# A change to a kernel

A Trainium2 kernel in raw Bass. Each change is traced through the code before it is run; then its result is given, and at the end why.

## The inputs

From the reference program:

~~~python
kernel_name = 'mk_decoder_preln_d1_seqx_r4_0f9587'
~~~

The reference program's inputs, by name, type and shape:

~~~text
x: float32 [4, 512, 512]
ctx_512: float32 [4, 512, 128]
L0_attn_wq_w: float32 [512, 512]
L0_attn_wq_b: float32 [512]
L0_attn_wk_w: float32 [512, 128]
L0_attn_wk_b: float32 [128]
L0_attn_wv_w: float32 [512, 128]
L0_attn_wv_b: float32 [128]
L0_attn_o_w: float32 [512, 512]
L0_attn_o_b: float32 [512]
L0_xattn_W: float32 [1, 256]
L0_xattn_b: float32 [1]
L0_ffn_gate_w: float32 [8, 512]
L0_ffn_w1: float32 [8, 512, 704]
L0_ffn_w2: float32 [8, 352, 512]
L0_ffn_sw1: float32 [352, 512]
L0_ffn_sw2: float32 [352, 512]
L0_ffn_sw3: float32 [512, 352]
~~~

## The kernel

This version passes the check below. Parts that the changes do not touch are left out, as marked.

~~~python
from contextlib import ExitStack
import concourse.bass as bass
from concourse import mybir
F32 = mybir.dt.float32
F16 = mybir.dt.float16
BF16 = mybir.dt.bfloat16
I32 = mybir.dt.int32
U32 = mybir.dt.uint32
ALU = mybir.AluOpType
ACT = mybir.ActivationFunctionType
AX = mybir.AxisListType
B, T, D = 4, 512, 512
P = 128
NT = T // P
KC = D // P
HEADS, KVH, DK = 16, 4, 32
REP = HEADS // KVH
CTX = 128
NE, FF = 8, 352
TOK = B * T
# ... lines 21 to 23 left out
FCH = [(0, 128), (128, 128), (256, 96)]
W1N = KC * 2 * FF
W2N = len(FCH) * D
WN = 2 * (W1N + W2N)
WSCALE = 256.0
# ... lines 29 to 34 left out
SLAB = 3
# ... lines 36 to 42 left out
OUT_BANK = [5, 7, 5, 7]
ROW_BANK = [0, 2, 6]
XT_BANK = [6, 7, 0, 1]
NQKV = D + 2 * P
# ... lines 47 to 50 left out
class Chain:
    def __init__(self, eng, sem, base=0):
        self.eng, self.sem, self.base, self.n = eng, sem, base, 0
    def link(self, ins, carrier=None):
        self.n += 1
        ins.then_inc(self.sem, 1)
        if carrier is None:
            self.eng.wait_ge(self.sem, self.base + self.n)
        else:
            wait_apart(self.eng, self.sem, self.base + self.n, carrier)
def decoder_kernel(nc, x, ctx, wq, wk, wv, bqk, bv, wo, bo, wi, wj, b_x, gate, w1, w2, cosT, sinT,
                   out, h3d, xsd, x3d, disp, yd):
# ... lines 63 to 66 left out
    with ExitStack() as stack:
        def sb(name, shape, dt):
            return stack.enter_context(nc.sbuf_tensor(name, shape, dt))
        def sem(name):
            return stack.enter_context(nc.semaphore(name))
        W = sb("W", [P, (NE + 1) * WN], F16)
        ident = sb("ident", [P, P], F32)
        stage = sb("stage", [P, W1N + W2N], F32)
        arena = sb("arena", [P, ARENA], F32)
        used = {"w": SLAB * WN // 2, "a": 0}
        Wf = W[:, :].bitcast(F32)
        def take(where, n):
            o = used[where]
            used[where] = o + n
            assert used[where] <= ((NE + 1) * WN // 2 if where == "w" else ARENA), (where, used)
            return (Wf if where == "w" else arena)[:, o:o + n]
        def take16(where, n):
            return take(where, n // 2).bitcast(F16)
        wstage = stage[:, 0:KC * NQKV].rearrange("p (k n) -> p k n", k=KC)
        stats = take("w", NT * 6).rearrange("p (t s) -> p t s", t=NT)
        mv = take("w", NT * 2).rearrange("p (t s) -> p t s", t=NT)
        stats2 = take("w", NT * 6).rearrange("p (t s) -> p t s", t=NT)
        mv2 = take("w", NT * 2).rearrange("p (t s) -> p t s", t=NT)
        nw = take("w", 16).rearrange("p (k t) -> p k t", k=4)
        nw2 = take("w", 16).rearrange("p (k t) -> p k t", k=4)
        sib = take("w", 4)
        lnA = take("w", 4)
        lnB = take("w", 4)
        bx_sb = take("w", 2)
        xb = take("w", NT * D).rearrange("p (t d) -> p t d", t=NT)
        xparts = take("w", KC * T)
        xhi = xparts[:, 0:KC * T // 2].bitcast(F16).rearrange("p (k t) -> p k t", k=KC)
        xlo = xparts[:, KC * T // 2:].bitcast(F16).rearrange("p (k t) -> p k t", k=KC)
# ... lines 100 to 102 left out
        wo_hi = take16("w", KC * D).rearrange("p (k n) -> p k n", k=KC)
        wo_lo = take16("w", KC * D).rearrange("p (k n) -> p k n", k=KC)
        pT = take("w", 4 * 2 * T).rearrange("p (s h q) -> p s h q", s=4, h=2)
        cos_sb = take("w", T)
        sin_sb = take("w", T)
        th = take("w", NT * T).rearrange("p (t m) -> p t m", t=NT)
        wo_stage = th
        Qst = take16("w", HEADS * T).rearrange("p (h t) -> p h t", h=HEADS)
        qk_hi = take16("w", 5 * T).rearrange("p (c t) -> p c t", c=5)
        qk_lo = take16("w", 5 * T).rearrange("p (c t) -> p c t", c=5)
        ctx_sb = take("w", NT * CTX).rearrange("p (t d) -> p t d", t=NT)
        ctxT = take("w", T)
        bo_sb = take("w", D)
        bv_sb = take("w", P)
        wj_sb = take("w", P)
        V = take("w", NT * P).rearrange("p (t d) -> p t d", t=NT)
        ones32 = take("w", DK)
        mk = take("w", P // 2).bitcast(BF16)
        identb = take("w", P // 2).bitcast(BF16)
# ... lines 122 to 128 stand in the diff
        t1 = take("a", 2 * T).rearrange("p (s t) -> p s t", s=2)
        sh = take("a", T)
        rot = take("a", T)
        recip = rot
        Vn = sh.rearrange("p (t d) -> p t d", t=NT)
        zero = take("a", D)
        nm_hi = take16("a", T)
        nm_lo = take16("a", T)
        ps = stack.enter_context(nc.psum_tensor("ps", [P, 8, 512], F32))
        consts_ok = sem("consts_ok")
        zero_ok = sem("zero_ok")
# ... lines 140 to 146 left out
        stage_in = [sem("stage_in_w1"), sem("stage_in_w2")]
# ... lines 148 to 151 left out
        st_out = sem("st_out")
# ... lines 153 to 172 left out
        p_ok = sem("p_ok")
        mask_ok = sem("mask_ok")
        pv_ok = sem("pv_ok")
        oT_ok = sem("oT_ok")
        oTp_ok = sem("oTp_ok")
        wo_in = sem("wo_in")
        wo_hi_ok = sem("wo_hi_ok")
        wo_ok = sem("wo_ok")
        xrb_ok = sem("xrb_ok")
        op_ps = sem("op_ps")
        x2_ok = sem("x2_ok")
# ... lines 184 to 190 stand in the diff
        rc_ok = sem("rc_ok")
        ch_ln = sem("ch_ln")
        ch_rope = sem("ch_rope")
        vc_ok = sem("vc_ok")
        ch_op = sem("ch_op")
        b_in = [sem(f"b_in{i}") for i in range(2)]
        x3_in = [sem(f"x3_in{i}") for i in range(2)]
        y_out = [sem(f"y_out{i}") for i in range(2)]
        bt_ps = sem("bt_ps")
        bhi_ok = sem("bhi_ok")
        blo_ok = sem("blo_ok")
# ... lines 202 to 240 left out
        bx = takeb(2 * D).rearrange("p (s d) -> p s d", s=2)
        yb = takeb(2 * D).rearrange("p (s d) -> p s d", s=2)
        x3b = takeb(2 * D).rearrange("p (s d) -> p s d", s=2)
# ... lines 244 to 254 left out
        assert ub["o"] <= 2 * NT * D
        ub["o"] = 2 * NT * D
        bhi = takeb(D).bitcast(F16).rearrange("p (s k t) -> p s k t", s=2, k=KC)
        blo = takeb(D).bitcast(F16).rearrange("p (s k t) -> p s k t", s=2, k=KC)
# ... lines 259 to 279 left out
        rows16 = Wf[:, (NE - 1) * WN // 2:(NE - 1) * WN // 2 + TT * D].rearrange("p (t d) -> p t d", t=TT)
        fb0 = WN // 2
        gd = Wf[:, fb0:fb0 + 4 * D].rearrange("p (s c d) -> p s c d", s=2, c=2)
        ge = Wf[:, fb0 + 4 * D:fb0 + 8 * D].rearrange("p (s c d) -> p s c d", s=2, c=2)
        fin = stage[:, 4 * D:6 * D].rearrange("p (s d) -> p s d", s=2)
        xs = stage[:, 6 * D:8 * D].rearrange("p (s d) -> p s d", s=2)
        def static(v):
            return isinstance(v, int)
        def w_cols(off, o, n, rows_=P):
            return W[0:rows_, off + o:off + o + n] if static(off) else W[0:rows_, bass.ds(off + o, n)]
        def dram_rows(t_, base, n=P):
            return t_[base:base + n, :] if static(base) else t_[bass.ds(base, n), :]
# ... lines 292 to 299 left out
                    step(j * 2 + 5, 1, j + 2)
            for i in range(first + 2 * loops, n + 2):
                step(i, (i + base) % 2, i // 2)
        def batches(eng, stage_fn):
            stage_fn(0)
            with eng.Fori(1, B - 2) as b:
                stage_fn(b)
            stage_fn(B - 2)
            stage_fn(B - 1)
        def has(b, ahead):
            return not static(b) or 0 <= b + ahead < B
# ... lines 311 to 316 stand in the diff
            def load_x(b):
                sp.wait_ge(xt_ok, b * NT)
                sp.dma_start(xb, dram_rows(x_rows, b * T, T).rearrange("(t p) d -> p t d", p=P)).then_inc(x_in, 16)
            def load_ctx(b):
                sp.wait_ge(ctxT_ps, b)
                sp.dma_start(ctx_sb, dram_rows(ctx_rows, b * T, T).rearrange("(t p) d -> p t d", p=P))\
                    .then_inc(ctx_ld, 16)
            def load_stacks(b):
                sp.wait_ge(pair_ok, 2 * PAIRS * b)
                sp.wait_ge(rope_ok, 5 * b + 1)
                for c in range(KVH):
                    k_hi, k_lo = qk_hi[32 * c:32 * c + 32, 4, :], qk_lo[32 * c:32 * c + 32, 4, :]
                    for at, src in ((0, k_hi), (32, k_hi), (64, k_lo)):
                        sp.dma_start(Kst[at:at + 32, c, :], src).then_inc(kst_in, 16)
                sp.wait_ge(rope_ok, 5 * b + 5)
                for r in range(REP):
                    q_hi, q_lo = qk_hi[32 * r:32 * r + 32, 0:4, :], qk_lo[32 * r:32 * r + 32, 0:4, :]
                    for at, src in ((0, q_hi), (32, q_lo), (64, q_hi)):
                        sp.dma_start(Qst[at:at + 32, r:HEADS:REP, :], src).then_inc(qst_in, 16)
            def load_negmax(b):
                sp.wait_ge(nmhi_ok, b + 1)
                sp.wait_ge(nmlo_ok, b + 1)
# ... lines 339 to 353 stand in the diff
            for dst, src in ((bqk_sb[:, 0:5], bqk), (cos_sb, cosT), (sin_sb, sinT), (bv_sb, bv), (wj_sb, wj),
                             (wi_sb[:, 0:1], wi), (bx_sb[:, 0:1], b_x), (bo_sb, bo)):
                sp.dma_start(dst, src).then_inc(par_in, 16)
            sp.dma_start(wo_stage, wo.rearrange("(k p) n -> p k n", p=P)).then_inc(wo_in, 16)
            load_ctx(0)
            load_x(1)
            load_stacks(0)
            sp.wait_ge(zero_ok, 1)
            with sp.Fori(0, RT) as i:
                sp.dma_start(disp[bass.ds(i * P, P), :], zero).then_inc(zeroed, 16)
            def batch(b):
                load_negmax(b)
# ... lines 366 to 376 stand in the diff
            sp.dma_start(g_f, gate.rearrange("(k p) e -> p k e", p=P)).then_inc(g_in, 16)
            def load_rows(b):
                sp.dma_start(rows16[:, b * NT:(b + 1) * NT, :],
# ... lines 380 to 386 stand in the diff
                fb = base - TT
                first = 0 if mode == "shared" else ST
                src, src0 = (disp, 0) if mode == "routed" else (h3d, first * P)
                dst, dst0 = {"shared": (xsd, 0), "routed": (yd, 0), "final": (out_rows, first * P)}[mode]
                def load(i, slot, src=src, src0=src0):
                    if not (static(i) and i + fb < 2):
                        sp.wait_ge(bt_ps, i + (base - 1))
                    sp.dma_start(bx[:, slot, :], dram_rows(src, i * P + src0)).then_inc(b_in[slot], 16)
                def step(i, k, h):
                    if not static(i) or i + 2 < n:
                        load(i + 2, k)
                    elif mode == "routed" and i < n:
                        load(i + 2, k, h3d, (ST - n) * P)
                    if not static(i) or i >= 2:
                        sp.wait_ge(y_ok, i + (fb - 1))
                        sp.dma_start(dram_rows(dst, i * P + (dst0 - 2 * P)), yb[:, k, :]).then_inc(y_out[k], 16)
# ... lines 403 to 406 left out
                    if mode != "routed" and i < n:
                        sp.dma_start(x3b[:, i % 2, :], x3d[(first + i) * P:(first + i + 1) * P, :])\
# ... lines 409 to 411 left out
                    if mode == "shared":
                        for u in units_at[i]:
                            load_half(2 + u)
                def load_half(u):
                    if u < 2 * (NE + 1 - SLAB):
                        sp.wait_ge(wlo_ok, 2 * SLAB + u - 1)
                        s, half = SLAB + u // 2, u % 2
                        o, _, cols, r = halves[half]
                        sp.dma_start(stage[:, o:o + cols].rearrange("p (k n) -> p k n", n=r),
                                     (w1, w2)[half][s].rearrange("(k p) n -> p k n", p=P)).then_inc(stage_sp[half], 16)
# ... lines 422 to 424 left out
                if mode == "shared":
                    load_rows(B - 1)
# ... lines 427 to 438 left out
        def _(pool):
# ... lines 440 to 450 left out
            def rope_cos(b):
                for k in range(5):
                    pool.wait_ge(qb_ok, 5 * b + k + 1)
                    pool.wait_ge(rope_ok, 5 * b + max(0, k - 1))
                    pool.tensor_tensor(t1[:, k % 2, :], qb[:, k % 2, :], cos_sb, ALU.mult).then_inc(t1_ok, 1)
            def add_bias(b):
                pool.wait_ge(xr_in, 16 * b + 16)
                for t in range(NT):
                    pool.tensor_tensor(xr[:, t, :], xr[:, t, :], bo_sb, ALU.add).then_inc(xrb_ok, 1)
            def select(b):
                for u in range(PAIRS):
                    wait_apart(pool, p_ok, PAIRS * b + u + 1, pool_waits)
# ... lines 463 to 494 stand in the diff
            pool.memset(on_b, 1.0).then_inc(bconst, 1)
            pool.wait_ge(pz, 3)
            pool.affine_select(out=lt_b, in_=lt_b, compare_op=ALU.is_gt, fill=0.0, base=0,
                               pattern=[[1, P]], channel_multiplier=-1).then_inc(bconst, 1)
            for dst, pattern in ((iota8, [[0, TT], [1, NE]]), (it128, [[0, NE], [P, 16]]), (itile, [[1, RT], [0, NE]])):
                pool.iota(dst, pattern=pattern, base=0, channel_multiplier=0,
                          allow_small_or_imprecise_dtypes=True).then_inc(bconst, 1)
            pool.wait_ge(zeroed, 16 * RT)
            pool.wait_ge(route_ok, 1)
            for t in range(TT):
                if t % NT == 0:
                    pool.wait_ge(row_in[t // NT], 16)
                for c in range(2):
                    pool.indirect_dma_start(disp[:, :], bass.IndirectOffsetOnAxis(ap=slot_i[:, c, t:t + 1], axis=0),
# ... lines 509 to 512 left out
            for t in range(ST):
# ... lines 514 to 516 left out
                for c in range(2):
                    pool.indirect_dma_start(gd[:, t % 2, c, :], None, yd[:, :],
                                            bass.IndirectOffsetOnAxis(ap=slot_i[:, c, ST + t:ST + t + 1], axis=0))\
                        .then_inc(gd_in[t % 2], 16)
                for c in range(2):
                    pool.indirect_dma_start(ge[:, t % 2, c, :], None, yd[:, :],
                                            bass.IndirectOffsetOnAxis(ap=slot_i[:, c, t:t + 1], axis=0))\
                        .then_inc(ge_in[t % 2], 16)
        @block.scalar
        def _(a):
            def project(b):
                a.wait_ge(proj_ok, 7 * b)
                for t in range(NT):
                    a.wait_ge(xt_ok, NT * b + t + 1)
                    a.activation(xhi[:, :, t * P:(t + 1) * P],
                                 ps[:, XT_BANK[t], :].rearrange("p (k t) -> p k t", k=KC), ACT.Copy).then_inc(xhi_ok, 1)
                if static(b) and b == 0:
                    a.wait_ge(par_in, 16 * NPAR)
                for k in range(5):
                    a.wait_ge(proj_ok, 7 * b + k + 1)
                    a.wait_ge(rope_ok, 5 * b + max(0, k - 1))
                    a.activation(qb[:, k % 2, :], ps[:, PROJ_BANK[k], :], ACT.Identity,
                                 bias=bqk_sb[:, CHUNK[k]:CHUNK[k] + 1], scale=1.0 / WSCALE).then_inc(qb_ok, 1)
            def context(b):
                a.wait_ge(ctxT_ps, b + 1)
                a.activation(ctxT, ps[:, 4, :], ACT.Copy).then_inc(ctxT_ok, 1)
                a.wait_ge(sj_ps, b + 1)
                a.wait_ge(sib_ok, b + 1)
                a.wait_ge(x3_ok, NT * b)
                if static(b) and b == 0:
                    a.wait_ge(wo_ok, 1)
                for t in range(NT):
                    a.activation(th[:, t, :], ps[:, 4, :], ACT.Tanh, bias=sib[:, t:t + 1], scale=0.5).then_inc(th_ok, 1)
            def negmax(b):
                a.wait_ge(mt_ps, b + 1)
                a.wait_ge(nm_in, 32 * b)
                a.activation(nm_hi[0:HEADS, :], ps[0:HEADS, 5, :], ACT.Copy, scale=-1.0).then_inc(nmhi_ok, 1)
            def exps(b):
                for u in range(PAIRS):
                    n = T - P * (u // 2 % NT)
                    a.wait_ge(pair_ok, PAIRS * (2 * b + 1) + u + 1) if static(b) else \
                        a.wait_ge(pair_ok, b * (2 * PAIRS) + (PAIRS + u + 1))
                    if not static(b) or PAIRS * b + u >= 4:
                        if static(b) or u >= 4:
                            a.wait_ge(pv_ok, PAIRS * b + (u - 3))
                        else:
                            a.wait_ge(pv_ok, PAIRS * b)
                    a.activation(pT[:, u % 4, :, 0:n], ps[:, 2 * (u % 2):2 * (u % 2) + 2, 0:n], ACT.Exp, scale=SC)\
                        .then_inc(p_ok, 1)
            def high_part(s, half):
                o, dst, n, _ = halves[half]
                if static(s) and s > SLAB:
                    a.wait_ge(stage_sp[half], (s - SLAB) * 16)
                    if s >= NE - 1:
                        a.wait_ge(sc_out[0], 32 * first_rows)
                    if s == NE:
                        a.wait_ge(sc_out[1], 32 * (TT - first_rows))
# ... lines 574 to 583 stand in the diff
            project(0)
            def copy_values(b):
                a.wait_ge(v_ok, 2 * b + 2)
                a.wait_ge(pv_ok, PAIRS * b)
                a.activation(V, Vn, ACT.Copy).then_inc(vc_ok, 1)
            copy_values(0)
            a.wait_ge(wo_in, 16)
            a.activation(wo_hi, wo_stage, ACT.Copy, scale=WSCALE).then_inc(wo_hi_ok, 1)
            def batch(b):
                negmax(b)
                if has(b, 1):
                    project(b + 1)
                exps(b)
                context(b)
                if has(b, 1):
# ... lines 599 to 605 stand in the diff
                    a.wait_ge(bt_ps, i + 1)
                    if not static(i) or i >= 2:
                        a.wait_ge(lg_ps, i - 1)
                    a.activation(bhi[:, k, :, :], ps[:, 6 * k, :].rearrange("p (k t) -> p k t", k=KC), ACT.Copy)\
                        .then_inc(bhi_ok, 1)
                step(0, 0)
                step(1, 1)
                with a.Fori(1, TT // 2) as j:
                    step(j * 2, 0)
                    step(j * 2 + 1, 1)
            def tiles(base, n, mode):
                fb = base - TT
                def hi_part(i, k):
                    a.wait_ge(bt_ps, i + (base + 1))
                    if static(i) and i + fb < 2:
# ... lines 621 to 623 left out
                    a.activation(bhi[:, k, :, :], ps[:, 0, :].rearrange("p (k t) -> p k t", k=KC), ACT.Copy)\
                        .then_inc(bhi_ok, 1)
                def step(i, k, h):
                    if not static(i) or i < n:
                        a.wait_ge(up_ps, i + (fb + 1))
                        if not static(i) or i + fb >= 2:
                            a.wait_ge(act_ok, i + (fb - 1))
                        a.activation(sil[:, k, :], ps[:, 1 + 2 * k, 0:FF], ACT.Silu, scale=1.0 / WSCALE)\
                            .then_inc(silu_ok, 1)
                    if not static(i) or i + 1 < n:
                        hi_part(i + 1, 1 - k)
                    if not static(i) or 1 <= i <= n:
                        a.wait_ge(at_ps, i + fb)
                        if not static(i) or i + fb >= 3:
                            a.wait_ge(dn_ps, i + (fb - 2))
                        a.activation(ahi[:, 1 - k, :, :], ps[:, 5, 0:3 * P].rearrange("p (k t) -> p k t", k=3), ACT.Copy)\
                            .then_inc(ahi_ok, 1)
                    if mode == "routed" and (not static(i) or i >= 2):
                        a.wait_ge(dn_ps, i + (fb - 1))
                        a.wait_ge(y_out[k], h * 16 + (fb // 2 - 1) * 16)
                        a.activation(yb[:, k, :], ps[:, 6, :], ACT.Copy, scale=1.0 / WSCALE).then_inc(y_ok, 1)
# ... lines 645 to 653 left out
            a.wait_ge(st_out, 16 * 2 * NT * B)
# ... lines 655 to 658 left out
        def _(v):
            def newton(ch, mv_, nw_):
                var, half, tmp, y = (nw_[:, i, :] for i in range(4))
                ch.link(v.tensor_scalar(var, mv_[:, :, 1], EPS, None, ALU.add))
                ch.link(v.tensor_scalar(tmp.bitcast(I32), var.bitcast(I32), 1, None, ALU.arith_shift_right))
                ch.link(v.tensor_scalar(half, var, -0.5, None, ALU.mult))
                ch.link(v.tensor_scalar(y.bitcast(I32), tmp.bitcast(I32), -1, MAGIC, ALU.mult, ALU.add))
                for _ in range(3):
                    ch.link(v.tensor_tensor(tmp, y, y, ALU.mult))
                    ch.link(v.tensor_tensor(tmp, tmp, half, ALU.mult))
                    ch.link(v.scalar_tensor_tensor(out=y, in0=tmp, scalar=1.5, in1=y, op0=ALU.add, op1=ALU.mult))
            def norm_stats(ch, src, st, mv_):
                for t in range(NT):
                    ins = v.bn_stats(st[:, t, :], src[:, t, :])
                ch.link(ins, v_waits)
                for t in range(NT):
                    ins = v.bn_aggr(mv_[:, t, :], st[:, t, :])
                ch.link(ins)
            def x_chain(b):
                return Chain(v, ch_ln, b * N_LN)
            def x_stats(b, ch):
                v.wait_ge(x_in, 16 * b + 16)
                norm_stats(ch, xb, stats, mv)
            def x_divide():
                for t in range(NT):
                    v.tensor_scalar(xb[:, t, :], xb[:, t, :], mv[:, t, 0:1], nw[:, 3, t:t + 1], ALU.subtract,
                                    ALU.mult).then_inc(xn_ok, 1)
# ... lines 686 to 690 left out
            def low_parts_of_rows(b):
                for t in range(NT):
                    v.wait_ge(xhi_ok, NT * b + t + 1)
                    v.tensor_tensor(xlo[:, :, t * P:(t + 1) * P],
                                    ps[:, XT_BANK[t], :].rearrange("p (k t) -> p k t", k=KC),
                                    xhi[:, :, t * P:(t + 1) * P], ALU.subtract).then_inc(xlo_ok, 1)
            def rotate(b):
# ... lines 698 to 701 left out
                for k in range(6):
# ... lines 703 to 705 left out
                    if k >= 1:
                        c = CHUNK[k - 1]
                        v.tensor_tensor(qk_lo[:, c, :], rot, qk_hi[:, c, :], ALU.subtract).then_inc(rope_ok, 1)
                    if k < 5:
                        ch.link(exchange)
                        ch.link(v.tensor_tensor(sh, sh, sin_sb, ALU.mult))
# ... lines 712 to 717 left out
            def values(b):
                for half in range(2):
                    v.wait_ge(proj_ok, 7 * b + 6 + half)
                    for i in range(2):
                        ins = v.scalar_tensor_tensor(out=Vn[:, 2 * half + i, :],
                                                     in0=ps[:, V_BANK[half], i * P:(i + 1) * P], scalar=1.0 / WSCALE,
                                                     in1=bv_sb, op0=ALU.mult, op1=ALU.add)
                    ins.then_inc(v_ok, 1)
            def maxima(b):
# ... lines 727 to 735 left out
                v.scalar_tensor_tensor(out=nm_lo[0:HEADS, :], in0=ps[0:HEADS, 5, :], scalar=-1.0,
                                       in1=nm_hi[0:HEADS, :], op0=ALU.mult, op1=ALU.subtract).then_inc(nmlo_ok, 1)
            def normalise(b, c):
                v.wait_ge(pv_ok, PAIRS * b + (8 * c + 8))
                v.wait_ge(oTp_ok, KVH * b + c)
                rc0 = 2 * c + 1
                v.reciprocal(recip, ps[:, GROUP_BANK[c] + 1, :]).then_inc(rc_ok, 1)
                v.wait_ge(rc_ok, b * (2 * KVH) + rc0)
                v.tensor_tensor(recip, ps[:, GROUP_BANK[c], :], recip, ALU.mult).then_inc(oT_ok, 1)
                v.wait_ge(oT_ok, KVH * b + (c + 1))
                v.tensor_copy(oT_hi[:, c, :], recip).then_inc(rc_ok, 1)
                v.wait_ge(rc_ok, b * (2 * KVH) + (rc0 + 1))
                v.tensor_tensor(oT_lo[:, c, :], recip, oT_hi[:, c, :], ALU.subtract).then_inc(oTp_ok, 1)
            def context(b):
                v.wait_ge(si_ps, b + 1)
# ... lines 751 to 785 stand in the diff
                o, dst, n, _ = halves[half]
                v.wait_ge(whi_ok, s * 2 + (half + 1))
                v.scalar_tensor_tensor(out=w_cols(s * WN, dst + n, n), in0=stage[:, o:o + n], scalar=WSCALE,
                                       in1=w_cols(s * WN, dst, n), op0=ALU.mult, op1=ALU.subtract).then_inc(wlo_ok, 1)
            v.memset(Kst[96:98, :, :], 1.0).then_inc(kones_ok, 1)
            norm_x(0)
            low_parts_of_rows(0)
            v.wait_ge(wqkv_hi_ok, 1)
            v.scalar_tensor_tensor(out=wqkv_lo.rearrange("p k n -> p (k n)"), in0=stage[:, 0:KC * NQKV], scalar=WSCALE,
                                   in1=wqkv_hi.rearrange("p k n -> p (k n)"), op0=ALU.mult,
                                   op1=ALU.subtract).then_inc(wqkv_ok, 1)
# ... lines 797 to 801 left out
            v.scalar_tensor_tensor(out=wo_lo, in0=wo_stage, scalar=WSCALE, in1=wo_hi, op0=ALU.mult,
                                   op1=ALU.subtract).then_inc(wo_ok, 1)
            def batch(b):
                maxima(b)
                if has(b, 1):
                    low_parts_of_rows(b + 1)
                    rotate(b + 1)
                    values(b + 1)
                ch = after_chain(b - 1) if has(b, -1) else None
                if ch:
                    x2_stats(b - 1, ch)
                normalise(b, 0)
# ... lines 814 to 832 stand in the diff
                add_output(b, 3)
            batches(v, batch)
            rch = Chain(v, r_dve)
            v.wait_ge(g_in, 16)
            rch.link(v.tensor_scalar(g_f, g_f, WSCALE, None, ALU.mult))
            v.memset(ps[96:P, 5, 2 * P:3 * P], 0.0).then_inc(g_ok, 1)
            rch.link(v.tensor_copy(g_hi, g_f))
            v.tensor_tensor(g_lo, g_f, g_hi, ALU.subtract).then_inc(g_ok, 1)
            def route_tiles(first, last):
                def lo_part(i, k):
                    v.wait_ge(bhi_ok, i + 1)
                    v.tensor_tensor(blo[:, k, :, :], ps[:, 6 * k, :].rearrange("p (k t) -> p k t", k=KC), bhi[:, k, :, :],
                                    ALU.subtract).then_inc(blo_ok, 1)
                def take_logits(i, k):
                    v.wait_ge(lg_ps, i + 1)
                    v.tensor_scalar(LG[:, i, :], ps[:, 7 - 2 * k, 0:NE], 1.0 / WSCALE, None, ALU.mult).then_inc(lg_ok, 1)
# ... lines 849 to 854 left out
            ch = after_chain(B - 1)
            route_tiles(0, NT)
            x2_stats(B - 1, ch)
            route_tiles(NT, 2 * NT)
            form_x3(B - 1, ch)
            route_tiles(2 * NT, 3 * NT)
            x3_stats(B - 1, ch)
            form_h3(B - 1, ch)
            route_tiles(3 * NT, TT)
            def best_two():
# ... lines 865 to 872 left out
                v.tensor_tensor(EX, srt, srt[:, :, 0:1].to_broadcast([P, TT, NE]), ALU.subtract).then_inc(diff_ok, 1)
# ... lines 874 to 892 left out
            def place_pairs():
                rch.link(v.tensor_tensor(cmt, itile, nte[:, 2:3, :].to_broadcast([P, RT, NE]), ALU.is_ge))
                rch.link(v.tensor_reduce(toff_f[:, 0:RT], cmt, AX.X, ALU.add))
                rch.link(v.tensor_scalar(toff_f[:, 0:RT], toff_f[:, 0:RT], float(NE - 1), float(WN), ALU.min, ALU.mult))
                v.tensor_scalar(toff[:, 0:RT], toff_f[:, 0:RT], float(WN), None, ALU.add).then_inc(table_ok, 1)
                rch.link(v.tensor_tensor(nte[:, 3, :], nte[:, 2, :], nte[:, 1, :], ALU.subtract))
                rch.link(v.tensor_scalar(nte[:, 3, :], nte[:, 3, :], float(P), None, ALU.mult))
                rch.link(v.tensor_tensor(R, ps[:, 7, 0:TT * NE].rearrange("p (t e) -> p t e", t=TT), pre, ALU.add))
                rch.link(v.tensor_tensor(R, R, nte[:, 3:4, :].to_broadcast([P, TT, NE]), ALU.add))
                for c, one_hot in ((0, M1), (1, M2)):
                    rch.link(v.tensor_tensor(one_hot, one_hot, R, ALU.mult))
                    rch.link(v.tensor_reduce(slot_f[:, c, :], one_hot, AX.X, ALU.add))
                v.tensor_copy(slot_i, slot_f).then_inc(route_ok, 1)
            def weigh_pairs():
# ... lines 907 to 909 left out
                for c in range(2):
                    rch.link(v.tensor_tensor(zs[:, 2 + c, :], EX[:, :, c], zs[:, 1, :], ALU.mult))
# ... lines 912 to 914 left out
                for c in range(2):
                    rch.link(v.tensor_tensor(w12[:, c, :], zs[:, 2 + c, :], zs[:, 1, :], ALU.mult))
            def tiles(base, n, mode):
                fb = base - TT
                def lo_part(i, k):
                    v.wait_ge(bhi_ok, i + (base + 1))
                    v.tensor_tensor(blo[:, k, :, :], ps[:, 0, :].rearrange("p (k t) -> p k t", k=KC), bhi[:, k, :, :],
                                    ALU.subtract).then_inc(blo_ok, 1)
                def add_rows(acc, rows, t, k):
                    nonlocal added
                    for c in range(2):
                        ins = v.scalar_tensor_tensor(out=acc, in0=rows[:, k, c, :], scalar=w12[:, c, t:t + 1], in1=acc,
                                                     op0=ALU.mult, op1=ALU.add)
# ... lines 928 to 933 left out
                def step(i, k, h):
                    if not static(i) or i < n:
                        v.wait_ge(silu_ok, i + (fb + 1))
                        if not static(i) or i + fb >= 2:
                            v.wait_ge(at_ps, i + (fb - 1))
                        v.scalar_tensor_tensor(out=act[:, k, :], in0=ps[:, 2 + 2 * k, 0:FF], scalar=1.0 / WSCALE,
                                               in1=sil[:, k, :], op0=ALU.mult, op1=ALU.mult).then_inc(act_ok, 1)
                    if not static(i) or i + 1 < n:
                        lo_part(i + 1, 1 - k)
                    if not static(i) or 1 <= i <= n:
                        v.wait_ge(ahi_ok, i + fb)
                        v.tensor_tensor(alo[:, 1 - k, :, :], ps[:, 5, 0:3 * P].rearrange("p (k t) -> p k t", k=3),
                                        ahi[:, 1 - k, :, :], ALU.subtract).then_inc(alo_ok, 1)
# ... lines 947 to 959 left out
                    if mode != "routed" and i >= 2:
# ... lines 961 to 965 left out
                        v.scalar_tensor_tensor(out=yb[:, k, :], in0=ps[:, 6, :], scalar=1.0 / WSCALE, in1=x3b[:, s, :],
                                               op0=ALU.mult, op1=ALU.add).then_inc(y_ok, 1)
                    if mode == "shared":
# ... lines 969 to 972 left out
                        for u in units_at[i]:
                            low_part(SLAB + u // 2, u % 2)
# ... lines 975 to 979 left out
            v.wait_ge(st_out, 16 * 2 * NT * B)
# ... lines 981 to 984 left out
        def _(pe):
            def project(b):
# ... lines 987 to 995 left out
                if static(b) and b == 0:
                    pe.wait_ge(wqkv_hi_ok, 1)
                terms = ((wqkv_hi, xhi), (wqkv_hi, xlo), (wqkv_lo, xhi))
                for k, c in enumerate(CHUNK):
# ... lines 1000 to 1002 left out
                    for wpart, xpart in terms:
                        if k == 0 and xpart is xlo:
                            pe.wait_ge(xlo_ok, NT * b + NT)
                        if static(b) and b == 0 and k == 0 and wpart is wqkv_lo:
# ... lines 1007 to 1012 left out
                for half in range(2):
                    pe.wait_ge(qb_ok, 5 * b + (4 + half))
                    for i in range(2):
                        t, n = 2 * half + i, 0
                        for wpart, xpart in terms:
                            for kc in range(KC):
                                ins = pe.matmul(ps[:, V_BANK[half], i * P:(i + 1) * P], xpart[:, kc, t * P:(t + 1) * P],
                                                wpart[:, kc, D + P:NQKV], start=(n == 0), stop=(n == 3 * KC - 1))
# ... lines 1021 to 1058 left out
            def attend(b):
                LAG = 2
                def products(u):
                    c, j, r2 = u // 8, u // 2 % NT, u % 2
                    n = T - P * j
                    pe.wait_ge(mask_ok, PAIRS * b + (u + 1))
                    if u % 8 == 0:
# ... lines 1066 to 1069 left out
                        elif c == 1:
                            if has(b, 1):
# ... lines 1072 to 1074 left out
                    for bank, left in ((GROUP_BANK[c], V[:, j, c * DK:(c + 1) * DK]), (GROUP_BANK[c] + 1, ones32)):
                        for i in range(2):
                            r = 2 * r2 + i
                            ins = pe.matmul(ps[r * DK:(r + 1) * DK, bank, P * j:T], left, pT[:, u % 4, i, 0:n],
# ... lines 1079 to 1081 left out
                for u in range(PAIRS + LAG):
                    if u < PAIRS:
# ... lines 1084 to 1088 left out
                        for i in range(2):
                            ins = pe.matmul(ps[:, 2 * (u % 2) + i, 0:T - P * j], Kst[0:98, c, P * j:P * (j + 1)],
                                            Qst[0:98, REP * c + 2 * r2 + i, P * j:T], start=True, stop=True)
# ... lines 1092 to 1094 left out
            def output(b):
                pe.wait_ge(oTp_ok, KVH * b + KVH)
                pe.wait_ge(sib_ok, b + 1)
                if static(b) and b == 0:
                    pe.wait_ge(wo_ok, 1)
                for t in range(NT):
# ... lines 1101 to 1103 left out
                    for opart, wpart in ((oT_hi, wo_hi), (oT_hi, wo_lo), (oT_lo, wo_hi)):
                        for c in range(KC):
                            ins = pe.matmul(ps[:, OUT_BANK[t], :], opart[:, c, t * P:(t + 1) * P], wpart[:, c, :],
# ... lines 1107 to 1113 left out
            def batch(b):
                row_scores(b)
                if has(b, 1):
# ... lines 1117 to 1121 left out
            def router():
                def transpose_rows(i, k):
                    own = i >= (B - 1) * NT
# ... lines 1125 to 1130 left out
                    for c in range(KC):
                        row = (xr[:, i % NT, :] if own else rows16[:, i, :])[:, c * P:(c + 1) * P]
# ... lines 1133 to 1150 left out
            def tiles(base, n, mode):
                fb = base - TT
                def transpose_rows(i, k, h):
                    pe.wait_ge(b_in[k], 16 * ((i + fb) // 2 + 1) if static(i) else h * 16 + (fb // 2 + 1) * 16)
# ... lines 1155 to 1158 left out
                def expert_of(i):
                    if mode != "routed":
                        return 0
                    at = toff[0:1, i:i + 1] if static(i) else toff[0:1, bass.ds(i, 1)]
                    return pe.value_load(at, min_val=WN, max_val=NE * WN)
                def up(i, k):
                    off = expert_of(i)
                    pe.wait_ge(blo_ok, i + (base + 1))
                    if not static(i) or i + fb >= 2:
                        pe.wait_ge(act_ok, i + (fb - 1))
                    n = 0
                    for left, part in ((bhi, 0), (bhi, 1), (blo, 0)):
                        for c in range(KC):
                            for g in range(2):
                                ins = pe.matmul(ps[:, 1 + 2 * k + g, 0:FF], left[:, k, c, :],
                                                w_cols(off, part * W1N + c * 2 * FF + g * FF, FF),
# ... lines 1175 to 1177 left out
                def down(i, k):
                    off = expert_of(i)
                    pe.wait_ge(alo_ok, i + (fb + 1))
                    pe.wait_ge(y_ok, i + fb) if not static(i) or i + fb >= 1 else None
                    n = 0
                    for left, part in ((ahi, 0), (ahi, 1), (alo, 0)):
                        for c, (_, r) in enumerate(FCH):
                            ins = pe.matmul(ps[:, 6, :], left[0:r, k, c, :],
                                            w_cols(off, 2 * W1N + part * W2N + c * D, D, r), start=(n == 0), stop=(n == 8))
                            n += 1
                    ins.then_inc(dn_ps, 1)
                def step(i, k, h):
                    if not static(i) or i < n:
                        up(i, k)
                    if not static(i) or i + 1 < n:
                        transpose_rows(i + 1, 1 - k, h + i % 2 if static(i) else h + k)
                    if not static(i) or 1 <= i <= n:
                        pe.wait_ge(act_ok, i + fb)
                        if not static(i) or i + fb >= 2:
                            pe.wait_ge(alo_ok, i + (fb - 1))
                        for c, (o, r) in enumerate(FCH):
                            ins = pe.transpose(ps[0:r, 5, c * P:(c + 1) * P], act[:, 1 - k, o:o + r], ident[:, :])
                        ins.then_inc(at_ps, 1)
                    if not static(i) or i >= 2:
# ... lines 1202 to 1209 left out
            pe.wait_ge(x2_ok, NT * B)
            pe.wait_ge(g_ok, 2)
            router()
            pe.wait_ge(wlo_ok, 2)
            tiles(TT, ST, "shared")
            pe.wait_ge(wlo_ok, 2 * (NE + 1))
# ... lines 1216 to 1219 left out
def rope_tables():
    import numpy as np
    half = DK // 2
    inv = (1.0 / 10000.0 ** (np.arange(half, dtype=np.float32) / np.float32(half))).astype(np.float32)
    ang = np.arange(T, dtype=np.float32)[None, :] * inv[:, None]
# ... lines 1225 to 1227 left out
def kernel(**inputs):
# ... lines 1229 to 1236 left out
    w1 = np.concatenate([np.concatenate([g["L0_ffn_sw1"].T, g["L0_ffn_sw2"].T], axis=1)[None], g["L0_ffn_w1"]])
    w2 = np.concatenate([g["L0_ffn_sw3"].T[None], g["L0_ffn_w2"]])
    w2 = np.concatenate([w2, np.zeros((NE + 1, len(FCH) * P - FF, D), np.float32)], axis=1)
    ins = {
        "x": g["x"], "ctx": g["ctx_512"], "wq": g["L0_attn_wq_w"], "wk": g["L0_attn_wk_w"], "wv": g["L0_attn_wv_w"],
        "bqk": np.concatenate([g["L0_attn_wq_b"], g["L0_attn_wk_b"]]).reshape(5, P).T,
        "bv": np.broadcast_to(g["L0_attn_wv_b"], (P, P)),
        "wo": g["L0_attn_o_w"], "bo": np.broadcast_to(g["L0_attn_o_b"], (P, D)),
        "wi": W12[0, :CTX].reshape(CTX, 1), "wj": np.broadcast_to(W12[0, CTX:].reshape(CTX, 1), (CTX, P)),
        "b_x": np.broadcast_to(g["L0_xattn_b"], (P, 1)), "gate": g["L0_ffn_gate_w"].T,
        "w1": w1, "w2": w2, "cosT": cosT, "sinT": sinT,
# ... lines 1248 to 1253 left out
    aps["out"] = nc.dram_tensor("out_0", (B, T, D), mb.dt.float32, kind="ExternalOutput").ap()
    for name, n in (("h3d", TOK), ("xsd", TOK), ("x3d", TOK), ("disp", RT * P), ("yd", RT * P)):
        aps[name] = nc.dram_tensor(name, (n, D), mb.dt.float32).ap()
# ... lines 1257 to 1259 left out
~~~

## The check

Each version is built for the chip and then run in the instruction-level simulator with its race detector on. The run must end, and the outputs must be finite and agree with the reference within bounds. A version can fail by a data race, a semaphore race, a deadlock, NaN or inf, wrong values, a read of memory that it has not written, or a refusal by the build. The simulator fills memory that was never written with NaN and refuses most reads of bytes that still belong to an earlier tile.

## Change 1, to the kernel above

~~~diff
--- before.py
+++ after.py
@@ -122,7 +122,7 @@
         m = take("w", NT * HEADS).rearrange("p (t h) -> p t h", t=NT)
         bqk_sb = take("w", 6)
         wi_sb = take("w", 2)
-        x2 = take("a", NT * D).rearrange("p (t d) -> p t d", t=NT)
+        x3s = take("a", NT * D).rearrange("p (t d) -> p t d", t=NT)
         xr = take("a", NT * D).rearrange("p (t d) -> p t d", t=NT)
         Kst = take16("a", KVH * T).rearrange("p (c t) -> p c t", c=KVH)
         qb = take("a", 2 * T).rearrange("p (s t) -> p s t", s=2)
@@ -184,7 +184,6 @@
         x3_ok = sem("x3_ok")
         h3_ok = sem("h3_ok")
         whi_ok = sem("whi_ok")
-        wst_ok = sem("wst_ok")
         wlo_ok = sem("wlo_ok")
         row_in = [sem(f"row_in{i}") for i in range(B)]
         wqkv_hi_ok = sem("wqkv_hi_ok")
@@ -311,6 +310,8 @@
         first_rows = -(-(WN // 2) // D)
         units_at = ((), (0, 1), (2,), (3, 4), (5,), (6, 7), (8,), (9,), (10,), (11,))
         halves = ((0, 0, W1N, 2 * FF), (W1N, 2 * W1N, W2N, D))
+        def h3_place(b):
+            return xr if static(b) and b == B - 1 else x3s
         block = stack.enter_context(nc.Block())
         @block.sync
         def _(sp):
@@ -339,15 +340,16 @@
                 sp.dma_start(Qst[96:97, :, :], nm_hi[0:HEADS, :]).then_inc(nm_in, 16)
                 sp.dma_start(Qst[97:98, :, :], nm_lo[0:HEADS, :]).then_inc(nm_in, 16)
             def load_xr(b):
-                sp.wait_ge(st_out, 16 * 2 * NT * b)
+                sp.wait_ge(x3_ok, NT * b)
                 sp.dma_start(xr, dram_rows(x_rows, b * T, T).rearrange("(t p) d -> p t d", p=P)).then_inc(xr_in, 16)
-            def store_rows(b):
+            def store_x3(b):
                 for t in range(NT):
                     sp.wait_ge(x3_ok, NT * b + t + 1)
-                    sp.dma_start(dram_rows(x3d, b * T + t * P), x2[:, t, :]).then_inc(st_out, 16)
+                    sp.dma_start(dram_rows(x3d, b * T + t * P), x3s[:, t, :]).then_inc(st_out, 16)
+            def store_h3(b):
                 for t in range(NT):
                     sp.wait_ge(h3_ok, NT * b + t + 1)
-                    sp.dma_start(dram_rows(h3d, b * T + t * P), xr[:, t, :]).then_inc(st_out, 16)
+                    sp.dma_start(dram_rows(h3d, b * T + t * P), h3_place(b)[:, t, :]).then_inc(st_out, 16)
             load_x(0)
             for lo, n, src in ((0, D, wq), (D, P, wk), (D + P, P, wv)):
                 sp.dma_start(wstage[:, :, lo:lo + n], src.rearrange("(k p) n -> p k n", p=P)).then_inc(wqkv_in, 16)
@@ -366,11 +368,13 @@
                 if has(b, 2):
                     load_x(b + 2)
                 if has(b, -1):
-                    store_rows(b - 1)
+                    store_x3(b - 1)
                 load_xr(b)
                 if has(b, 1):
                     load_stacks(b + 1)
                     load_ctx(b + 1)
+                if has(b, -1):
+                    store_h3(b - 1)
             batches(sp, batch)
             sp.wait_ge(sj_ps, B)
             sp.wait_ge(xrb_ok, NT * B)
@@ -380,7 +384,8 @@
                              h3d[b * T:(b + 1) * T, :].rearrange("(t p) d -> p t d", p=P)).then_inc(row_in[b], 16)
             for b in range(B - 1):
                 load_rows(b)
-            store_rows(B - 1)
+            store_x3(B - 1)
+            store_h3(B - 1)
             sp.wait_ge(zeroed, 16 * RT)
             sp.wait_ge(st_out, 16 * 2 * NT * B)
             def tiles(base, n, mode):
@@ -463,32 +468,27 @@
                     blk = pT[:, u % 4, :, 0:P]
                     pool.affine_select(out=blk, in_=blk, compare_op=ALU.is_ge, fill=0.0, base=0,
                                        pattern=[[0, 2], [1, P]], channel_multiplier=-1).then_inc(mask_ok, 1)
-            def load_half(s, h):
-                src = (w1, w2)[h]
-                src = src[s:s + 1] if static(s) else src[bass.ds(s, 1)]
-                o, _, n, r = halves[h]
-                pool.dma_start(stage[:, o:o + n].rearrange("p (k n) -> p k n", n=r),
-                               src.rearrange("o (k p) n -> p (o k) n", p=P)).then_inc(stage_in[h], 16)
-            def low_parts(s):
-                for h, (o, dst, n, _) in enumerate(halves):
-                    pool.wait_ge(wst_ok, s * 2 + (h + 1))
-                    pool.tensor_tensor(w_cols(s * WN, dst + n, n), stage[:, o:o + n], w_cols(s * WN, dst, n),
-                                       ALU.subtract).then_inc(wlo_ok, 1)
-                    pool.wait_ge(wlo_ok, s * 2 + (h + 1))
-                    load_half(s + 1, h)
+            def load_expert(s):
+                for h in range(2):
+                    if not (static(s) and s == 0):
+                        pool.wait_ge(wlo_ok, s * 2 + (h - 1))
+                    src = (w1, w2)[h]
+                    src = src[s:s + 1] if static(s) else src[bass.ds(s, 1)]
+                    o, _, n, r = halves[h]
+                    pool.dma_start(stage[:, o:o + n].rearrange("p (k n) -> p k n", n=r),
+                                   src.rearrange("o (k p) n -> p (o k) n", p=P)).then_inc(stage_in[h], 16)
             pool.wait_ge(par_in, 16 * NPAR)
             rope_cos(0)
             pool.wait_ge(wqkv_ok, 1)
             pool.wait_ge(qst_in, 16 * 3 * REP)
-            for h in range(2):
-                load_half(0, h)
+            load_expert(0)
             def batch(b):
                 if has(b, 1):
                     rope_cos(b + 1)
                 select(b)
                 add_bias(b)
                 if has(b, 1):
-                    low_parts(b)
+                    load_expert(b + 1)
             batches(pool, batch)
             pool.wait_ge(st_out, 16 * 2 * NT * B)
             pool.memset(lt_b, 1.0).then_inc(pz, 1)
@@ -574,10 +574,6 @@
                 else:
                     a.wait_ge(stage_in[half], s * 16 + 16)
                 a.activation(w_cols(s * WN, dst, n), stage[:, o:o + n], ACT.Copy, scale=WSCALE).then_inc(whi_ok, 1)
-            def scale_stage(s, half):
-                st = stage[:, halves[half][0]:halves[half][0] + halves[half][2]]
-                a.wait_ge(whi_ok, s * 2 + (half + 1))
-                a.activation(st, st, ACT.Copy, scale=WSCALE).then_inc(wst_ok, 1)
             a.wait_ge(wqkv_in, 48)
             a.activation(wqkv_hi[:, :, 0:D], wstage[:, :, 0:D], ACT.Copy, scale=WSCALE)
             a.activation(wqkv_hi[:, :, D:NQKV], wstage[:, :, D:NQKV], ACT.Copy, scale=WSCALE).then_inc(wqkv_hi_ok, 1)
@@ -599,7 +595,6 @@
                     copy_values(b + 1)
                     for half in range(2):
                         high_part(b, half)
-                        scale_stage(b, half)
             batches(a, batch)
             def router():
                 def step(i, k):
@@ -751,35 +746,36 @@
                 v.wait_ge(th_ok, NT * b)
                 v.tensor_scalar(sib, ps[:, 5, 0:NT], bx_sb[:, 0:1], 0.5, ALU.add, ALU.mult).then_inc(sib_ok, 1)
             def add_output(b, t):
-                if t == 0:
-                    v.wait_ge(st_out, 16 * 2 * NT * b)
                 v.wait_ge(op_ps, NT * b + (t + 1))
                 v.wait_ge(xrb_ok, NT * b + (t + 1))
-                v.scalar_tensor_tensor(out=x2[:, t, :], in0=ps[:, OUT_BANK[t], :], scalar=1.0 / WSCALE,
+                v.scalar_tensor_tensor(out=xr[:, t, :], in0=ps[:, OUT_BANK[t], :], scalar=1.0 / WSCALE,
                                        in1=xr[:, t, :], op0=ALU.mult, op1=ALU.add).then_inc(x2_ok, 1)
             def after_chain(b):
                 return Chain(v, ch_op, b * N_AFTER)
             def x2_stats(b, ch):
                 v.wait_ge(x2_ok, NT * b + NT)
-                norm_stats(ch, x2, stats2, mv2)
+                norm_stats(ch, xr, stats2, mv2)
                 newton(ch, mv2, nw2)
                 ch.link(v.tensor_tensor(lnB, mv2[:, :, 0], nw2[:, 3, :], ALU.mult))
                 v.tensor_scalar(lnA, nw2[:, 3, :], 0.4, 1.0, ALU.mult, ALU.add)
                 ch.link(v.tensor_scalar(lnB, lnB, -0.4, 0.3, ALU.mult, ALU.add))
             def form_x3(b, ch):
                 v.wait_ge(th_ok, NT * b + NT)
-                for t in range(NT):
-                    ch.link(v.tensor_scalar(x2[:, t, :], x2[:, t, :], lnA[:, t:t + 1], lnB[:, t:t + 1], ALU.mult,
+                v.wait_ge(st_out, 16 * 2 * NT * b)
+                for t in range(NT):
+                    ch.link(v.tensor_scalar(x3s[:, t, :], xr[:, t, :], lnA[:, t:t + 1], lnB[:, t:t + 1], ALU.mult,
                                             ALU.add))
-                    v.scalar_tensor_tensor(out=x2[:, t, :], in0=th[:, t, :], scalar=0.3, in1=x2[:, t, :],
+                    v.scalar_tensor_tensor(out=x3s[:, t, :], in0=th[:, t, :], scalar=0.3, in1=x3s[:, t, :],
                                            op0=ALU.mult, op1=ALU.add).then_inc(x3_ok, 1)
             def x3_stats(b, ch):
                 v.wait_ge(x3_ok, NT * b + NT)
-                norm_stats(ch, x2, stats2, mv2)
+                norm_stats(ch, x3s, stats2, mv2)
                 newton(ch, mv2, nw2)
             def form_h3(b, ch):
-                for t in range(NT):
-                    v.tensor_scalar(xr[:, t, :], x2[:, t, :], mv2[:, t, 0:1], nw2[:, 3, t:t + 1], ALU.subtract,
+                if h3_place(b) is x3s:
+                    v.wait_ge(st_out, b * (16 * 2 * NT) + 16 * NT)
+                for t in range(NT):
+                    v.tensor_scalar(h3_place(b)[:, t, :], x3s[:, t, :], mv2[:, t, 0:1], nw2[:, 3, t:t + 1], ALU.subtract,
                                     ALU.mult).then_inc(h3_ok, 1)
                 assert ch.n == N_AFTER, ch.n
             def low_part(s, half):
@@ -814,19 +810,24 @@
                 if ch:
                     form_x3(b - 1, ch)
                 normalise(b, 1)
+                normalise(b, 2)
                 if ch:
                     x3_stats(b - 1, ch)
-                    form_h3(b - 1, ch)
-                normalise(b, 2)
                 normalise(b, 3)
                 context(b)
+                if ch:
+                    form_h3(b - 1, ch)
                 add_output(b, 0)
+                if has(b, 1):
+                    low_part(b, 0)
                 if has(b, 2):
                     xch = x_chain(b + 2)
                     x_stats(b + 2, xch)
                 add_output(b, 1)
                 if has(b, 2):
                     newton(xch, mv, nw)
+                if has(b, 1):
+                    low_part(b, 1)
                 add_output(b, 2)
                 if has(b, 2):
                     x_divide()
~~~

### Trace

1. The diff, in order.
 - `x2` becomes `x3s` (arena, NT*D), with the same offset and size.
 - `wst_ok` is removed.
 - `h3_place(b)` is added: `xr` for a static `b == B-1`, else `x3s`.
 - SP: `load_xr(b)` waits on `x3_ok >= NT*b` instead of `st_out >= 128*b`. `store_rows` is split into `store_x3` and `store_h3`.
 - SP batch: `store_x3(b-1)` stands before `load_xr(b)`, and `store_h3(b-1)` at the end. The tail calls both for B-1.
 - Pool: `low_parts` goes; `load_expert(s)` waits on `wlo_ok` and only loads `stage`.
 - Scalar: `scale_stage` goes.
 - Vector: `add_output` writes `xr` in place and loses its `st_out` wait. `form_x3` goes `xr` to `x3s` with an `st_out` wait. `form_h3` writes `h3_place` with an `st_out` wait. `low_part(b, half)` joins the batch.

2. Expert weights. `low_part` waits on `whi_ok >= 2s+half+1` and increments `wlo_ok`; Scalar's `high_part` waits on `stage_in >= 16s+16`. For s=0, `load_expert(0)` follows `wqkv_ok`, the last read of the old `stage` contents. In batch 0 `load_expert(1)` waits on `wlo_ok >= 1`, then 2; in batch 2 `load_expert(3)` waits on 5, then 6. Could a load overwrite a half still being read? The low part is the last reader and itself waited for the high part, so `wlo_ok` covers both readers. All `wlo_ok` increments now come from Vector, in order. Expert 3 reaches `high_part` through `stage_in >= 64`, which is the fourth load. The arithmetic is stage*256 minus W, as with the scaled stage before. No gap here.

3. Can the new `low_part` close a cycle? Vector in batch b waits on `whi_ok` after `add_output(b, 0)`. Scalar reaches `high_part(b)` after `context(b)`, which needs `sib_ok` (Vector, earlier in the batch) and `x3_ok >= 4b` (earlier still), and after `copy_values(b+1)`, which needs `values(b+1)` (early in Vector's batch) and `pv_ok >= PAIRS*(b+1)`, that is, attend(b). Stage data for b was loaded at the end of Pool's batch b-1, behind `low_part(b-1)`. No step waits on a later one.

4. `x3s` across batches. `form_x3(b)` waits on `st_out >= 128*b`; `form_h3(b)` waits on `128*b+64`. For b=0 these are 0 and 64; for b=1, 128 and 192; for b=2, 256 and 320. Can 192 be reached by stores other than x3 and h3 of batch 0 and x3 of batch 1? `store_h3(1)` needs `h3_ok`, which comes only after that wait, so exactly the four x3 stores can supply the last 64. The in-place overwrite of `x3s` therefore follows the full completion of its x3 store.

5. Deadlock through `form_h3(b-1)` in Vector's batch b: it needs `store_x3(b-1)`, which on SP follows `load_negmax(b)` (fed by `maxima(b)`) and `load_x(b+2)` (fed by the projection of b+1). Neither depends on `form_h3`. `store_h3(b-1)` then follows `load_stacks(b+1)` and `load_ctx(b+1)`, and `form_x3(b)`, which needs it, is only in batch b+1. This ends.

6. `xr`. `load_xr(b)` overwrites rows read by `form_x3(b-1)`; that reading instruction is linked before the `x3_ok` increment on the same tile, and `x2_stats(b-1)` came before it. `xrb_ok` orders the bias add before `add_output`. For the last batch `form_h3(3)` writes `xr`, the place the router's `own` branch reads (`xr[:, i % NT, :]`). Names and sites agree. `ch.n` still counts four links in `form_x3`, so the `N_AFTER` assert is unmoved.

7. Waits lost with the removed lines. The old `sp.wait_ge(st_out, 16 * 2 * NT * b)` in `load_xr` had a second effect: at b=3 SP passed it only when `st_out` was 384, so every x3d and h3d store of batches 0, 1 and 2 had landed before SP went on. What now stands between `store_h3(2)` and the reads of h3d? After `batches(sp, batch)` SP has `sp.wait_ge(sj_ps, B)`, `sp.wait_ge(xrb_ok, NT * B)`, the `g_f` load, and then `for b in range(B - 1): load_rows(b)`. `load_rows(b)` is one `dma_start` from `h3d[b * T:(b + 1) * T, :]` into `rows16`, and holds no wait.

8. Which h3d rows are covered indirectly?
 - `store_h3(2)` waits on `h3_ok >= 12`, which comes from `form_h3(2)`, which waited on `st_out >= 320`. That means h3 of batches 0 and 1 and x3 of batch 2 have landed, so `load_rows(0)` and `load_rows(1)` are ordered.
 - For `load_rows(2)`, the writers are the four DMAs of `store_h3(2)` (`st_out` 320 to 384), the last instructions of SP's batch 3. `sj_ps` is a PE count on context scores. `xrb_ok >= 16` comes from Pool's `add_bias(3)`, fed by `xr_in >= 64`, and `load_xr(3)` is issued before `store_h3(2)`. Neither carries `st_out >= 384`.
 - Vector's `form_x3(3)` does wait on 384, but SP does not wait for it before `load_rows(2)`. `sp.wait_ge(st_out, 16 * 2 * NT * B)` comes after that loop.

9. Does issuing both from SP order them? The Trainium skill's DMA page says a DMA that reads bytes an earlier DMA writes can see stale data even on the same engine and queue; only the full completion semaphore orders them. The store splits 128 partitions and the reload covers `(t p)` rows over the same rings, with no semaphore between. Rows 1024 to 1535 of `h3d` are thus written and read with nothing ordering them.

10. The remaining tail: `load_rows(B - 1)` in the shared tiles follows the full `st_out` wait, so x3d and h3d reads from there on are covered. Lines of the router that wait on `row_in` come after the reload and do not order it behind the store.

11. Weighing. The weights, `x3s`, `xr` and deadlock checks close. The open place is `load_rows(2)` against `store_h3(2)` on DRAM `h3d`, unordered on every schedule because the covering wait in `load_xr` was replaced by `x3_ok`. The forecast is a data race; stale or wrong rows would only be its consequence. The doubt left is whether the detector takes two DMAs of one queue as ordered.

Verdict before the run: it fails with a data race (chance of passing: 22 in 100).

### Result

The version failed with a data race.

~~~text
RaceCondition: Single-core race (core 0)
READ(h3d) without proper synchronization with prior op WRITE(h3d) that updates st_out to 336, but this READ only waited on st_out >= 320. Both are SDMA packets (numbered per (queue, engine) ring, over the whole run, in the order their producers registered them): prior is packets on HWDGE queue of SP (qSPDynamicHW) engines 0,1,2,3,4,5,6,7,8,9,10,11,12,13,14,15 (#187 on engine 0); current is packets on HWDGE queue of SP (qSPDynamicHW) engines 0,1,2,3,4,5,6,7,8,9,10,11,12,13,14,15 (#194 on engine 0): same ring (engine 0), but no packet from #187 up to (not including) #194 carries DMB, and a bit o [cut]
Prior Instruction I-275 :  SP DMACopy wait:S[h3_ok]>=9 out=[dt.float32@h3d_set+524288:[[512, 128], [1, 512]]] in=[dt.float32@arena_set:[[9552, 128], [1, 512]]] queue=qSPDynamicHW mode=Copy oob_is_err=True cce_op=AluOpType.bypass single_packet=False ant_dge_precooked=True  update:S[st_out]+=16
Current Instruction I-287 :  SP DMACopy out=[dt.float32@W_set+34560:[[39168, 128], [512, 4], [1, 512]]] in=[dt.float32@h3d_set+524288:[[512, 128], [65536, 4], [1, 512]]] queue=qSPDynamicHW mode=Copy oob_is_err=True cce_op=AluOpType.bypass single_packet=False ant_dge_precooked=True  update:S[row_in2]+=16
~~~

## Trying a fix

Steps 7 to 9 found this: I-275 is the t = 0 store of `store_h3(2)` (`h3_ok` >= 9, `st_out` to 336), and I-287 is `load_rows(2)`, updating `row_in2`, ordered only after 320. SP must wait for 384, the count of all stores of three batches, before its `load_rows` loop.

~~~diff
--- before.py
+++ after.py
@@ -383,4 +383,5 @@
                 sp.dma_start(rows16[:, b * NT:(b + 1) * NT, :],
                              h3d[b * T:(b + 1) * T, :].rearrange("(t p) d -> p t d", p=P)).then_inc(row_in[b], 16)
+            sp.wait_ge(st_out, 16 * 2 * NT * (B - 1))
             for b in range(B - 1):
                 load_rows(b)
~~~

The wait for 384 needs all 24 stores of batches 0 to 2, all issued earlier on SP, and `store_x3(B - 1)` comes after it, so no later increment can fill the count. It cannot block, because no earlier store depends on `load_rows`. No memory is added. The remaining risk is a second fault in left-out lines, such as a reader that the moved low parts or the in-place `xr` no longer cover. Chance of passing: 88 in 100.

The patched version passed the check.

The pass confirms that the 384 wait cures the reported race and that no second fault shows in the simulator; the patched version was not run on a chip. It also holds back `load_rows(0)` and `load_rows(1)`, which 320 already covered, so they give up their overlap with `store_h3(2)`. A wait placed directly before `load_rows(2)` would keep that overlap. The change itself stays whole.

## Why change 1 failed

The rule comes from the Trainium skill's DMA page: one engine or queue does not order a DMA that reads after one that writes; only the full semaphore count does. Before the change, `load_xr(3)` waited for `16 * 2 * NT * b` after `store_rows(2)`, which protected these reads. The change made that wait `x3_ok` and moved the h3 stores behind `load_xr`. A chip could read stale rows (not run).

The trace in hindsight. Steps 7 to 9 decided it, and they hold: the lost wait in `load_xr`, the lower count inherited through `h3_ok`, and `load_rows(2)` as the one uncovered reload.

The doubt in step 11, whether the detector takes two DMAs of one queue as ordered, is settled: it reports the pair on the same ring. Step 8's reading of `sj_ps` as a PE count rests on left-out lines, as does part of step 3 on the PE order. The trace named no second fault, and the patched version showed none.

To carry over. When a wait on a store semaphore is replaced or stores are moved behind it, list every later DMA that reads those DRAM rows and check that a wait for the full count of the stores it reads still comes before it, on the issuing engine or through another engine's semaphore; sharing a queue does not order them.
